# A change to a kernel

A Trainium2 kernel in raw Bass. Each change is traced through the code before it is run; then its result is given, and at the end why.

## The inputs

The reference program's inputs, by name, type and shape:

~~~text
L0_attn_x: float32 [8, 1024, 128]
L0_attn_ln1_g: float32 [128]
L0_attn_ln1_b: float32 [128]
L0_attn_Wq: float32 [128, 1024]
L0_attn_Wk: float32 [128, 1024]
L0_attn_Wv: float32 [128, 1024]
L0_attn_Wo: float32 [1024, 128]
L0_attn_ln2_g: float32 [128]
L0_attn_ln2_b: float32 [128]
L0_attn_Wf1: float32 [128, 512]
L0_attn_Wf2: float32 [512, 128]
L0_ffn_ln1_g: float32 [128]
L0_ffn_ln1_b: float32 [128]
L0_ffn_w1: float32 [512, 128]
L0_ffn_b1: float32 [512]
L0_ffn_ln2_g: float32 [512]
L0_ffn_ln2_b: float32 [512]
L0_ffn_w2: float32 [128, 512]
L0_ffn_b2: float32 [128]
L1_attn_norm_w: float32 [128]
L1_attn_Wq: float32 [128, 128]
L1_attn_Wk: float32 [128, 64]
L1_attn_Wv: float32 [128, 64]
L1_attn_Wo: float32 [128, 128]
L1_attn_gate: float32 []
L1_attn_log_temperature: float32 []
L1_ffn_q_node_w: float32 [15, 128]
L1_ffn_q_node_b: float32 [15]
L1_ffn_q_w1: float32 [16, 128, 64]
L1_ffn_q_b1: float32 [16, 64]
L1_ffn_q_w2: float32 [16, 64, 128]
L1_ffn_q_b2: float32 [16, 128]
L1_ffn_k_node_w: float32 [15, 128]
L1_ffn_k_node_b: float32 [15]
L1_ffn_k_w1: float32 [16, 128, 64]
L1_ffn_k_b1: float32 [16, 64]
L1_ffn_k_w2: float32 [16, 64, 128]
L1_ffn_k_b2: float32 [16, 128]
L1_ffn_v_node_w: float32 [15, 128]
L1_ffn_v_node_b: float32 [15]
L1_ffn_v_w1: float32 [16, 128, 64]
L1_ffn_v_b1: float32 [16, 64]
L1_ffn_v_w2: float32 [16, 64, 128]
L1_ffn_v_b2: float32 [16, 128]
~~~

## The kernel

This version passes the check below. Parts that the changes do not touch are left out, as marked.

~~~python
from contextlib import ExitStack
import numpy as np
import concourse.bass as bass
from concourse import mybir
F32 = mybir.dt.float32
F32R = mybir.dt.float32r
BF16 = mybir.dt.bfloat16
I32 = mybir.dt.int32
ALU = mybir.AluOpType
ACT = mybir.ActivationFunctionType
AX = mybir.AxisListType
P = 128
NBANK = 8
PRIMED = 1
class Groups:
    def __init__(self, names, before, undrained=(0,) * NBANK, held=(), held_banks=()):
        self.undrained = undrained
        self.slot, count = {}, [0] * NBANK
        rings = {False: [k for k in range(NBANK) if k not in held_banks], True: list(held_banks)}
        turn = {False: 0, True: 0}
        for name in names:
            own = name[0] in held
            k = rings[own][turn[own] % len(rings[own])]
            turn[own] += 1
            self.slot[name] = (k, count[k])
            count[k] += 1
        self.before, self.per = list(before), count
    def after(self, rounds):
        return [b + rounds * p for b, p in zip(self.before, self.per)]
    def filled(self, name, i):
        k, u = self.slot[name]
        return i * self.per[k] + (self.before[k] + u + 1)
    def free(self, name, i):
        k, u = self.slot[name]
        return i * self.per[k] + (self.before[k] - self.undrained[k] + u + PRIMED)
    def drained(self, name, i):
        return self.free(name, i) + 1
def build(nc, t):
    ctx = ExitStack()
    with ctx:
        bank = [ctx.enter_context(nc.psum_tensor(f"bank{k}", [P, 512], F32)) for k in range(NBANK)]
        filled = [ctx.enter_context(nc.semaphore(f"filled{k}")) for k in range(NBANK)]
        drained = [ctx.enter_context(nc.semaphore(f"drained{k}")) for k in range(NBANK)]
        ident = ctx.enter_context(nc.sbuf_tensor("ident", [P, P], F32))
        last = phase_a(nc, t, ctx, bank, filled, drained, ident)
        phase_b(nc, t, ctx, bank, filled, drained, last, ident)
def round_of_phase_a(NM, NF, NS, NQ, PAIRS):
    steps = [("wo",)]
    steps += [(kind, m) for kind in "qk" for m in range(NM)]
    for n in range(NS * NQ + 4):
        if n == 0:
            steps += [("v", 0, h) for h in range(2)] + [("kt", 0, h) for h in range(2)]
        if n % NQ == 0 and n < NS * NQ:
            steps.append(("kbd", n // NQ))
        if n % NQ == 2 and n // NQ + 1 < NS:
            steps += [("v", n // NQ + 1, h) for h in range(2)] + [("kt", n // NQ + 1, h) for h in range(2)]
        if n < NS * NQ:
            steps.append(("sc", n))
        if 0 <= n - 2 < NS * NQ:
            steps.append(("av", n - 2))
            if (n - 2) % NQ == NQ - 1:
                steps += [("st", (n - 2) // NQ, r) for r in range(len(PAIRS))]
        if 0 <= n - 4 and (n - 4) % 2 == 1:
            steps.append(("tr", (n - 4) // 2))
    steps.append(("x1T",))
    tail = {("q", 5): [("x2T",)], ("k", 7): [("f1", m) for m in range(NF)], ("sc", 1): [("f2",)],
            ("sc", 7): [("x3T",)], ("sc", 8): [("w1", 0), ("w1", 1)], ("sc", 9): [("w1", 2), ("w1", 3)],
            ("sc", 13): [("hT", m) for m in range(NF)], ("av", 12): [("w2",)]}
    out = []
    for st in steps:
        out.append(st)
        out += tail.get(st, [])
    return out
def phase_a(nc, t, ctx, bank, filled, drained, ident):
    NB, T, D = t["L0_attn_x"].shape
    H, DH, NS = 16, 64, 4
    HF = t["L0_attn_Wf1"].shape[1]
    NC, NG, NM, NF, NQ = T // P, NB // NS, H * DH // P, HF // P, H // 4
    N = NS * P
    W = DH + 1
    ROUND = 12582912.0
    PAIRS = [(0, 3), (3, 6), (6, 8)]
    ROUNDS = NG * NC
    steps = round_of_phase_a(NM, NF, NS, NQ, PAIRS)
    blocks = [(kind, m) for kind in "qk" for m in range(NM)]
    TAIL = ("wo", "x2T", "f1", "f2", "x3T", "w1", "hT", "w2")
    NOBANK = ("kbd",)
    KBD_ORDER = [(0, 0), (1, 0), (0, 1), (1, 1)] + [(s, half) for s in range(2, NS) for half in range(2)]
    setup = Groups([("wsum", 0), ("wsum", 1), ("wT", 0), ("wT", 1)], [0] * NBANK)
    first = Groups([("x1T",)], setup.after(1), setup.after(1))
    body = Groups([st for st in steps if st[0] not in NOBANK], first.after(1), setup.after(1))
    final = Groups([st for st in steps if st[0] in TAIL], body.after(ROUNDS), setup.after(1))
    with ExitStack() as stack:
        sb = lambda name, shape, dt=F32: stack.enter_context(nc.sbuf_tensor(name, shape, dt))
        sem = lambda name: ctx.enter_context(nc.semaphore(name))
# ... lines 96 to 99 left out
        wo = sb("wo", [P, NM, D])
# ... lines 101 to 108 left out
        xs = sb("xs", [P, NS, D])
        xr = sb("xr", [P, NS, D])
        xn = sb("xn", [P, NS, D])
        hT = sb("hT", [P, N])
# ... lines 113 to 115 left out
        QT = sb("QT", [P, NM, N])
        KT = sb("KT", [P, NM, N])
        KBD = sb("KBD", [P, 2, NM, 2, P])
        Ktok = sb("Ktok", [P, 2, H * DH])
        V = sb("V", [P, 2, NM, 2, 2 * W])
        S = sb("S", [P, NS, NM, 2 * W])
        PT = sb("PT", [P, 4, 4, P])
        AO = sb("AO", [P, 2, H * DH])
        rden = sb("rden", [P, 4, 4])
        x1 = sb("x1", [P, NS, D])
        x01 = sb("x01", [P, NS, D])
        xn2 = sb("xn2", [P, NS, D])
        xa = sb("xa", [P, NS, D])
        xo = sb("xo", [P, NS, D])
        hT2 = sb("hT2", [P, N])
        GT = sb("GT", [P, NF, N])
        hb = sb("hb", [P, NS, HF])
        bst = sb("bst", [P, 2, NS, 6])
        mv = sb("mv", [P, 2, NS, 2])
        rs = sb("rs", [P, 2, 4, NS])
        pad = sb("pad", [P, 1])
        prime = sb("prime", [P, NBANK + 2])
        w1raw, w2raw = hb[:, 0, :], hb[:, 1, :]
        wabs = rs[:, 1, 3, 0:4]
        wqkv_raw = QT[:, :, :].rearrange("p m n -> p (m n)")[:, 0:3 * H * DH].rearrange("p (w n) -> p w n", w=3)
        w_loaded, w2_loaded = sem("w_loaded"), sem("w2_loaded")
        wabs_ready, wq_ready, wT_ready = sem("wabs_ready"), sem("wq_ready"), sem("wT_ready")
        zeroed, split_w = sem("zeroed"), sem("split_w")
        x_loaded, x_used = sem("x_loaded"), sem("x_used")
        xn_ready, xn2_ready = sem("xn_ready"), sem("xn2_ready")
        hhi_ready, hlo_ready = sem("hhi_ready"), sem("hlo_ready")
        exp_ready, phi_ready = sem("exp_ready"), sem("phi_ready")
        kbd_ready = sem("kbd_ready")
        state_ready = sem("state_ready")
        hact_ready, hn_ready = sem("hact_ready"), sem("hn_ready")
        xo_ready, xo_stored, xo_free = sem("xo_ready"), sem("xo_stored"), sem("xo_free")
        dve_step = sem("dve_step")
        block = stack.enter_context(nc.Block())
        def tile_of(ap, g, c):
            return ap.rearrange("b (c p) d -> p b c d", p=P)[:, bass.ds(g * NS, NS), bass.ds(c, 1), :] \
                .rearrange("p b c d -> p (b c) d")
        @block.sync
        def _(sp):
            for dst, src in ((w1raw.rearrange("p (m d) -> p m d", m=NF), t["L0_ffn_w1"].rearrange("(m p) d -> p m d", p=P)),
                             (w2raw, t["L0_ffn_w2"]), (ident[:, :], t["c_ident"]), (mask[:, :], t["c_mask"])):
                sp.dma_start(dst, src).then_inc(w_loaded, 16)
            for n, name in enumerate(("L0_attn_Wq", "L0_attn_Wk", "L0_attn_Wv")):
                sp.dma_start(wqkv_raw[:, n, :], t[name]).then_inc(w2_loaded, 16)
            for n, name in enumerate(("L0_attn_ln1_g", "L0_attn_ln1_b", "L0_attn_ln2_g", "L0_attn_ln2_b", "L0_ffn_ln1_g", "L0_ffn_ln1_b")):
                sp.dma_start(lng[:, n:n + 1], t[name].rearrange("(p a) -> p a", a=1)).then_inc(w2_loaded, 16)
            for n, name in enumerate(("L0_ffn_ln2_g", "L0_ffn_ln2_b")):
                for m in range(NF):
                    sp.dma_start(hln[:, n, m:m + 1], t[name][m * P:(m + 1) * P].rearrange("(p a) -> p a", a=1)).then_inc(w2_loaded, 16)
            sp.dma_start(wo[:, :, :], t["L0_attn_Wo"].rearrange("(m p) d -> p m d", p=P)).then_inc(w2_loaded, 16)
            sp.dma_start(wf1[:, :], t["L0_attn_Wf1"]).then_inc(w2_loaded, 16)
            sp.dma_start(wf2[:, :, :], t["L0_attn_Wf2"].rearrange("(m p) d -> p m d", p=P)).then_inc(w2_loaded, 16)
            sp.dma_start(b1r[:, :], t["L0_ffn_b1"].rearrange("(a n) -> a n", a=1).broadcast_to([P, HF])).then_inc(w2_loaded, 16)
            sp.dma_start(b2r[:, :], t["L0_ffn_b2"].rearrange("(a n) -> a n", a=1).broadcast_to([P, D])).then_inc(w2_loaded, 16)
            with sp.Fori(0, NG) as g:
                with sp.Fori(0, NC) as c:
                    i = g * NC + c
                    sp.wait_ge(x_used, i + PRIMED)
                    sp.dma_start(xs[:, :, :], tile_of(t["L0_attn_x"], g, c)).then_inc(x_loaded, 16)
            sp.wait_ge(x_used, ROUNDS + PRIMED)
            sp.dma_start(xs[:, :, :], tile_of(t["L0_attn_x"], 0, 0)).then_inc(x_loaded, 16)
        W2_DMAS = 3 + 6 + 2 * NF + 3 + 2
        @block.gpsimd
        def _(pool):
            for n, primed in enumerate(drained + [x_used, xo_free]):
                pool.memset(prime[:, n:n + 1], 0.0).then_inc(primed, PRIMED)
            pool.memset(ones[:, :], 1.0).then_inc(zeroed, 1)
            pool.memset(KBD[:, :, :, :, :], 0.0).then_inc(zeroed, 1)
            pool.memset(S[:, :, :, :], 0.0).then_inc(zeroed, 1)
            pool.memset(xr[:, :, :], 0.0).then_inc(zeroed, 1)
            pool.memset(V[:, :, :, 0, W:2 * W], 0.0).then_inc(zeroed, 1)
            pool.memset(V[:, :, :, 1, 0:W], 0.0).then_inc(zeroed, 1)
            pool.memset(V[:, :, :, 0, DH:W], 1.0).then_inc(zeroed, 1)
            pool.memset(V[:, :, :, 1, 2 * W - 1:2 * W], 1.0).then_inc(zeroed, 1)
            pool.wait_ge(zeroed, 8)
            def low_part(n):
                pool.wait_ge(hhi_ready, n * 2 + 2)
                pool.tensor_tensor(hlo[:, :], hT[:, :], hhi[:, :].bitcast(F32), ALU.subtract).then_inc(hlo_ready, 1)
            low_part(0)
            with pool.Fori(0, ROUNDS) as i:
                for s, half in KBD_ORDER:
                    if s == 0:
                        name = ("k", 4 * half + 3)
                        pool.wait_ge(drained[body.slot[name][0]], body.drained(name, i))
                    if s >= 2 and half == 0:
                        name = ("sc", (s - 1) * NQ - 1)
                        pool.wait_ge(filled[body.slot[name][0]], body.filled(name, i))
                    ms = slice(4 * half, 4 * half + 4)
                    for h in range(2):
                        r = slice(h * DH, (h + 1) * DH)
                        pool.tensor_tensor(KBD[r, s % 2, ms, h, :], KT[r, ms, s * P:(s + 1) * P],
                                           KBD[r, s % 2, ms, 1 - h, :], ALU.add).then_inc(kbd_ready, 1)
                low_part(i + 1)
                pool.wait_ge(xo_ready, i + 1)
                pool.dma_start(t["x_mid"][bass.ds(i, 1), :, :].rearrange("a p n -> (a p) n"),
                               xo[:, :, :].rearrange("p s d -> p (s d)")).then_inc(xo_stored, 16)
                pool.wait_ge(xo_stored, i * 16 + 16)
                pool.sem_inc(xo_free, 1)
            pool.wait_ge(xo_ready, ROUNDS + 1)
            pool.dma_start(t["x_mid"][ROUNDS, :, :], xo[:, :, :].rearrange("p s d -> p (s d)")).then_inc(xo_stored, 16)
            pool.wait_ge(xo_stored, 16 * (ROUNDS + 1))
        @block.scalar
        def _(act):
            act.wait_ge(w_loaded, 64)
            act.activation(tmp[:, 0, :], w1raw, ACT.Abs, accum_out=wabs[:, 0:1]).then_inc(wabs_ready, 1)
            act.activation(tmp[:, 1, :], w2raw, ACT.Abs, accum_out=wabs[:, 1:2]).then_inc(wabs_ready, 1)
            act.wait_ge(zeroed, 8)
            act.wait_ge(w2_loaded, 16 * W2_DMAS)
            def run(steps, grp, i):
                def full(name):
                    act.wait_ge(filled[grp.slot[name][0]], grp.filled(name, i))
                    return bank[grp.slot[name][0]]
                def freed(name, ins):
                    ins.then_inc(drained[grp.slot[name][0]], 1)
                def affine(name, out, k):
                    return act.activation(out, full(name)[:, :], ACT.Identity, scale=lng[:, 2 * k:2 * k + 1], bias=lng[:, 2 * k + 1:2 * k + 2])
                for st in steps:
                    kind = st[0]
                    if kind == "x1T":
                        affine(st, hT[:, :], 0).then_inc(hhi_ready, 1)
                        freed(st, affine(st, hhi[:, :], 0))
                        act.wait_ge(drained[grp.slot[st][0]], grp.drained(st, i))
                        act.sem_inc(hhi_ready, 1)
                    elif kind in ("x2T", "x3T"):
                        freed(st, affine(st, hT2[:, :], 1 if kind == "x2T" else 2))
                    elif kind in "qk":
# ... lines 246 to 249 left out
                        if n >= 4:
                            if n % 2 == 0:
                                act.wait_ge(phi_ready, i * NM + (n // 2 - 1))
                            else:
                                act.wait_ge(drained[grp.slot[blocks[n - 4]][0]], grp.drained(blocks[n - 4], i))
                        act.activation(tmp[:, n % 4, :], ps[:, :], ACT.Exp).then_inc(exp_ready, 1)
                        if n % 2 == 0:
# ... lines 257 to 272 left out
                    elif kind == "w1":
                        act.wait_ge(drained[grp.slot[st][0]], grp.drained(st, i))
                        act.activation(hb[:, st[1], :], hb[:, st[1], :], ACT.Gelu).then_inc(hact_ready, 1)
                    elif kind == "hT":
# ... lines 277 to 279 left out
            with act.Fori(0, ROUNDS) as i:
                run(steps, body, i)
            run([st for st in steps if st[0] in TAIL], final, 0)
        @block.vector
        def _(dve):
            count, base = [0], [0]
            def step(ins):
                count[0] += 1
                ins.then_inc(dve_step, 1)
                return count[0]
            def settle(n=None):
                dve.wait_ge(dve_step, base[0] + (count[0] if n is None else n))
            def do(ins):
                step(ins)
                settle()
            def layernorm(src, dst, ready, k):
                for s in range(NS):
                    n = step(dve.bn_stats(bst[:, k, s, :], src[:, s, :]))
                    yield
                settle(n)
                dve.memset(pad[:, :], 0.0)
                for s in range(NS):
                    n = step(dve.bn_aggr(mv[:, k, s, :], bst[:, k, s, :]))
                yield
                y, u, x = rs[:, k, 0, :], rs[:, k, 1, :], rs[:, k, 3, :]
                settle(n)
                n = step(dve.tensor_scalar(x, mv[:, k, :, 1], 1e-5, None, ALU.add))
                yield
                settle(n)
                n = step(dve.tensor_scalar(u.bitcast(I32), x.bitcast(I32), 1, None, ALU.logical_shift_right))
                yield
                settle(n)
                n = step(dve.tensor_scalar(y.bitcast(I32), u.bitcast(I32), -1.0, float(0x5F3759DF), ALU.mult, ALU.add))
                yield
                for _ in range(3):
                    settle(n)
                    n = step(dve.tensor_tensor(u, y, y, ALU.mult))
                    yield
                    settle(n)
                    n = step(dve.scalar_tensor_tensor(u, u, -0.5, x, ALU.mult, ALU.mult))
                    yield
                    settle(n)
                    n = step(dve.scalar_tensor_tensor(y, u, 1.5, y, ALU.add, ALU.mult))
                    yield
                settle(n)
                for s in range(NS):
                    ins = dve.tensor_scalar(dst[:, s, :], src[:, s, :], mv[:, k, s, 0:1], y[:, s:s + 1], ALU.subtract, ALU.mult)
                    if s < NS - 1 or ready is None:
                        n = step(ins)
                    else:
                        ins.then_inc(ready, 1)
                    yield
                if ready is None:
                    settle(n)
            dve.wait_ge(w_loaded, 64)
            for j, wraw in enumerate((w1raw, w2raw)):
                k = setup.slot[("wsum", j)][0]
                dve.wait_ge(filled[k], setup.filled(("wsum", j), 0))
                sc, inv = rs[:, 1, 2, 2 * j:2 * j + 1], rs[:, 1, 2, 2 * j + 1:2 * j + 2]
                do(dve.tensor_scalar(sc, bank[k][:, 0:1], 1.0 / (HF * D), 1e-5, ALU.mult, ALU.max))
                do(dve.reciprocal(sc, sc))
                do(dve.reciprocal(inv, sc))
                q = tmp[:, j, :]
                do(dve.tensor_scalar(q, wraw, sc, 2.0, ALU.mult, ALU.min))
                do(dve.tensor_scalar(q, q, -2.0, ROUND, ALU.max, ALU.add))
                do(dve.tensor_scalar(q, q, ROUND, 1.0, ALU.subtract, ALU.min))
                do(dve.tensor_scalar(q, q, -1.0, inv, ALU.max, ALU.mult))
                do(dve.tensor_tensor(q, q, wraw, ALU.subtract))
                dve.tensor_tensor(q, wraw, q, ALU.add).then_inc(wq_ready, 1)
                k = setup.slot[("wT", j)][0]
                dve.wait_ge(filled[k], setup.filled(("wT", j), 0))
                dst = w1T[:, :] if j == 0 else w2T[:, :, :].rearrange("p m d -> p (m d)")
                dve.tensor_copy(dst, bank[k][:, :]).then_inc(wT_ready, 1)
            dve.wait_ge(wT_ready, 2)
            dve.wait_ge(w2_loaded, 16 * W2_DMAS)
# ... lines 355 to 360 left out
            def run(steps, grp, i, late):
                weaving = [iter(()), iter(())]
                turn = [0]
                def weave(n):
                    for _ in range(n):
                        turn[0] = 1 - turn[0]
                        if next(weaving[turn[0]], True):
                            next(weaving[1 - turn[0]], None)
                def finish(lane=0):
                    for _ in weaving[lane]:
                        pass
                def full(name):
                    dve.wait_ge(filled[grp.slot[name][0]], grp.filled(name, i))
                    return bank[grp.slot[name][0]]
                def written(name):
                    dve.wait_ge(drained[grp.slot[name][0]], grp.drained(name, i))
                def freed(name, ins):
                    ins.then_inc(drained[grp.slot[name][0]], 1)
                def after_wo():
                    yield from layernorm(x1, xn2, xn2_ready, 1)
                def after_f2():
                    yield from layernorm(x01, xa, None, 1)
                    yield from layernorm(xa, xn2, xn2_ready, 1)
                def after_w1():
                    dve.wait_ge(hact_ready, late * NS + NS)
                    yield from layernorm(hb, hb, hn_ready, 1)
                def after_w2():
                    n = step(dve.tensor_tensor(x1[:, :, :], xa[:, :, :], x1[:, :, :], ALU.add))
                    yield
                    settle(n)
                    dve.wait_ge(xo_free, late + PRIMED)
                    yield from layernorm(x1, xo, xo_ready, 1)
                def next_tile():
                    dve.wait_ge(x_loaded, i * 16 + 32)
                    yield from layernorm(xs, xn, xn_ready, 0)
                tokens = lambda ap: ap[:, :].rearrange("p (s d) -> p s d", d=D)
                for st in steps:
                    kind = st[0]
                    if kind == "wo":
                        ps = full(st)
                        freed(st, dve.tensor_tensor(x1[:, :, :], xr[:, :, :], tokens(ps), ALU.add))
                        written(st)
                        step(dve.tensor_tensor(x01[:, :, :], xr[:, :, :], x1[:, :, :], ALU.add))
                        if grp is body:
                            settle()
                            dve.tensor_copy(xr[:, :, :], xs[:, :, :]).then_inc(x_used, 1)
                        weaving[0] = after_wo()
                    elif kind in ("x2T", "x3T"):
                        finish()
                    elif kind == "x1T":
                        finish(1)
                    elif kind in "qk":
                        n = st[1] + NM * (kind == "k")
                        e, dst = tmp[:, n % 4, :], (QT if kind == "q" else KT)[:, st[1], :]
                        if n % 2 == 0:
                            written(st)
                            dve.scalar_tensor_tensor(dst, e, 1.0, dst, ALU.min, ALU.add).then_inc(phi_ready, 1)
                        else:
                            dve.wait_ge(exp_ready, i * (2 * NM) + (n + 1))
# ... lines 420 to 432 left out
                    elif kind == "av":
# ... lines 434 to 443 left out
                        freed(st, dve.tensor_tensor(AO[:, s % 2, q * 256:(q + 1) * 256].rearrange("p (h d) -> p h d", d=DH),
                                                    ps[:, :, 0:DH], r.unsqueeze(2).broadcast_to([P, 4, DH]), ALU.mult))
                        weave(3)
                    elif kind == "st":
                        _, s, r = st
                        a, b = PAIRS[r]
                        ps = full(st)[:, 0:(b - a) * 2 * W].rearrange("p (m w) -> p m w", w=2 * W)
                        for h in range(2):
                            rows, cols = slice(h * DH, (h + 1) * DH), slice(h * W, (h + 1) * W)
                            ins = dve.tensor_tensor(S[rows, s, a:b, cols], S[rows, s, a:b, cols], ps[rows, :, cols], ALU.add)
                        freed(st, ins)
                        weave(1)
                    elif kind == "f2":
                        ps = full(st)
                        freed(st, dve.tensor_tensor(x01[:, :, :], x01[:, :, :], tokens(ps), ALU.add))
                        written(st)
                        weaving[0] = after_f2()
                    elif kind == "w1":
                        ps = full(st)
                        freed(st, dve.tensor_tensor(hb[:, st[1], :], ps[:, :], b1r[:, :], ALU.add))
                        if st[1] == NS - 1:
                            weaving[0] = after_w1()
                    elif kind == "hT" and st[1] == 0:
                        finish()
                    elif kind == "w2":
                        ps = full(st)
                        freed(st, dve.tensor_tensor(x1[:, :, :], tokens(ps), b2r[:, :].unsqueeze(1).broadcast_to([P, NS, D]), ALU.add))
                        written(st)
                        weaving[0] = after_w2()
                finish()
                dve.wait_ge(xo_ready, late + 1)
                if grp is body:
                    written(("st", NS - 1, len(PAIRS) - 1))
            LN = 2 * NS + 12 + NS - 1
            DVE_ROUND = 6 * LN + 1 + 2 + 2 * NS * NQ + NM
            base[0], count[0] = 0, setup_steps
            dve.wait_ge(x_loaded, 16)
            for _ in layernorm(xs, xn, xn_ready, 0):
                pass
            setup_steps = count[0]
            with dve.Fori(0, NG) as g:
                dve.memset(S[0:DH, :, :, 0:W], 0.0).then_inc(state_ready, 1)
                dve.memset(S[DH:P, :, :, W:2 * W], 0.0).then_inc(state_ready, 1)
                dve.wait_ge(state_ready, g * 2 + 2)
                dve.memset(pad[:, :], 0.0)
                with dve.Fori(0, NC) as c:
                    i = g * NC + c
                    base[0], count[0] = i * DVE_ROUND + setup_steps, 0
                    run(steps, body, i, i)
                    assert count[0] == DVE_ROUND, count[0]
# ... lines 494 to 496 left out
        def _(pe):
# ... lines 498 to 510 left out
            pe.wait_ge(split_w, 1)
            def run(steps, grp, i, g, late, tile):
                def take(name):
                    k = grp.slot[name][0]
                    pe.wait_ge(drained[k], grp.free(name, i))
                    return bank[k]
                def fill(name, ins):
                    ins.then_inc(filled[grp.slot[name][0]], 1)
                def ready(name):
                    k = grp.slot[name][0]
                    pe.wait_ge(drained[k], grp.drained(name, i))
                def transposes(name, x):
                    ps = take(name)
                    for s in range(NS):
                        ins = pe.transpose(ps[:, s * P:(s + 1) * P], x[:, s, :], ident[:, :])
                    fill(name, ins)
                for st in steps:
# ... lines 528 to 560 left out
                    elif kind == "kbd":
                        s = st[1]
                        pe.wait_ge(kbd_ready, i * (4 * NS) + 2 * (KBD_ORDER.index((s, 0)) + 1))
                        if s == 0:
                            pe.wait_ge(state_ready, g * 2 + 2)
                    elif kind == "sc":
                        n = st[1]
                        s, q = n // NQ, n % NQ
                        if q == NQ // 2:
                            pe.wait_ge(kbd_ready, i * (4 * NS) + 2 * (KBD_ORDER.index((s, 1)) + 1))
                        ps = take(st)
                        for h in range(4):
# ... lines 573 to 607 left out
                    elif kind in ("x2T", "x3T"):
                        pe.wait_ge(xn2_ready, late * 2 + (1 if kind == "x2T" else 2))
                        transposes(st, xn2)
                        ready(st)
# ... lines 612 to 627 left out
                    elif kind == "hT":
                        m = st[1]
                        if m == 0:
                            pe.wait_ge(hn_ready, late + 1)
                        ps = take(st)
                        for s in range(NS):
# ... lines 634 to 644 left out
def phase_b(nc, t, ctx, bank, filled, drained, last, ident):
    NB, T, D = t["L0_attn_x"].shape
    NC = T // P
    NH, KV, HD = 4, 2, 32
    SIDE = t["x_mid"].shape[2] // D
    NT, NL, LW = 3, 16, 64
    NM = NL * LW // P
    HC = NC // 2
    TREES = "qkv"
    units = [(j, h) for j in range(NC) for h in range(NH)]
    NU = len(units)
    def pieces(j):
        return [(a, min(4, j + 1 - a)) for a in range(0, j + 1, 4)]
# ... lines 658 to 700 left out
    before, undrained = last
    pre = Groups([("pre", 0), ("pre", 1)], before, undrained)
    gb = Groups(order, pre.after(1), [a + b for a, b in zip(undrained, pre.per)], held=("av", "o"), held_banks=(6, 7))
    tgroups = [st for st in attn1 if st[0] == "t"]
    tindex = {st: n for n, st in enumerate(tgroups)}
    NTG = len(tgroups)
    SOFT = 1.0 / np.sqrt(np.float32(D))
    with ExitStack() as stack:
        sb = lambda name, shape, dt=F32: stack.enter_context(nc.sbuf_tensor("b_" + name, shape, dt))
        sem = lambda name: ctx.enter_context(nc.semaphore("b_" + name))
        wqkv = sb("wqkv", [P, 2 * D])
        wo = sb("wo", [P, D])
# ... lines 713 to 726 left out
        X = sb("X", [P, NC, D])
        Y = sb("Y", [P, NC, D])
        O = sb("O", [P, NC, D])
        xn = sb("xn", [P, NC, D])
        hT = sb("hT", [P, T])
        sq = sb("sq", [P, NC, 6 * HD])
        QN = sb("QN", [P, NC, 6, HD])
        QS = sb("QS", [P, NC, NH, 4, HD])
        KS = sb("KS", [P, NC, KV, 4, HD])
        QST = sb("QST", [P, NC, NH, P], F32R)
        KST = sb("KST", [P, KV, T], F32R)
        V = sb("V", [P, NC, 96])
        Pb = sb("Pb", [P, 3, T])
        PTb = sb("PTb", [P, 4, 4, P])
        AO = sb("AO", [P, 2, D])
        AOT = sb("AOT", [P, T])
# ... lines 743 to 750 left out
        F = sb("F", [P, 2, T])
# ... lines 752 to 756 left out
        mv = sb("mv", [P, NC, 2])
        rs = sb("rs", [P, 4, 48])
        w_loaded, zeroed, pre_ready = sem("w_loaded"), sem("zeroed"), sem("pre_ready")
        x_loaded, x_used = sem("x_loaded"), sem("x_used")
# ... lines 761 to 787 left out
        def _(sp):
            sp.wait_ge(zeroed, 5)
            for dst, src in loads:
                sp.dma_start(dst, src).then_inc(w_loaded, 16)
            with sp.Fori(0, NB // SIDE) as g:
                with sp.Fori(0, SIDE) as s:
                    sp.wait_ge(x_used, g * (2 * SIDE) + s * 2 + PRIMED)
                    sp.dma_start(X[:, :, :], t["x_mid"][bass.ds(g * NC + 1, NC), :, bass.ds(s * D, D)]
                                 .rearrange("c p d -> p c d")).then_inc(x_loaded, 16)
        @block.gpsimd
        def _(pool):
            for n, primed in enumerate((x_used, out_free)):
                pool.memset(prime[:, n:n + 1], 0.0).then_inc(primed, PRIMED)
            pool.memset(nwraw[:, :], 0.0).then_inc(zeroed, 1)
            pool.memset(nthr[:, :], 0.0).then_inc(zeroed, 1)
# ... lines 803 to 812 left out
        def full(eng, name, b):
            k = gb.slot[name][0]
            eng.wait_ge(filled[k], gb.filled(name, b))
            return bank[k]
        def freed(name, ins):
            ins.then_inc(drained[gb.slot[name][0]], 1)
        def evacuated(eng, name, b):
            eng.wait_ge(drained[gb.slot[name][0]], gb.drained(name, b))
        @block.scalar
        def _(act):
# ... lines 823 to 826 left out
            with act.Fori(0, NB) as b:
# ... lines 828 to 840 left out
                for u, (j, h) in enumerate(units):
# ... lines 842 to 845 left out
                    for r, (a, n) in enumerate(pieces(j)):
                        ps = full(act, ("s", u, a), b)
                        act.activation(Pb[:, u % 3, a * P:(a + n) * P], ps[:, 0:n * P], ACT.Exp, scale=scal[:, 2:3], bias=nb[:, u % 4:u % 4 + 1],
                                       accum_out=sums[:, j % 2, h, r:r + 1]).then_inc(drained[gb.slot[("s", u, a)][0]], 1)
                for f in range(2):
                    ps = full(act, ("yT", f), b)
# ... lines 852 to 863 left out
                for j in range(NC):
# ... lines 865 to 867 left out
                    for a in range(2):
                        ps = full(act, ("S", j, a), b)
                        act.activation(Pb[:, j % 3, a * 512:(a + 1) * 512], ps[:, :], ACT.Exp, scale=float(SOFT), bias=nb[:, j % 4:j % 4 + 1],
                                       accum_out=sums[:, j // 4, j % 4, a:a + 1]).then_inc(drained[gb.slot[("S", j, a)][0]], 1)
        @block.vector
        def _(dve):
            count, base = [0], [0]
            def step(ins):
                count[0] += 1
                ins.then_inc(dve_step, 1)
            def settle():
                dve.wait_ge(dve_step, base[0] + count[0])
            def do(ins):
                step(ins)
                settle()
            def rsqrt(x, n):
                y, u = rs[:, 0, 0:n], rs[:, 1, 0:n]
                do(dve.tensor_scalar(u.bitcast(I32), x.bitcast(I32), 1, None, ALU.logical_shift_right))
                do(dve.tensor_scalar(y.bitcast(I32), u.bitcast(I32), -1.0, float(0x5F3759DF), ALU.mult, ALU.add))
                for _ in range(3):
                    do(dve.tensor_tensor(u, y, y, ALU.mult))
                    do(dve.scalar_tensor_tensor(u, u, -0.5, x, ALU.mult, ALU.mult))
                    do(dve.scalar_tensor_tensor(y, u, 1.5, y, ALU.add, ALU.mult))
                return y
            def stats(src, cs):
                for c in cs:
                    step(dve.bn_stats(bst[:, c, :], src[:, c, :]))
                settle()
                dve.memset(pad[:, :], 0.0)
                for c in cs:
                    step(dve.bn_aggr(mv[:, c, :], bst[:, c, :]))
                settle()
            def layernorm(src, dst, cs, ready):
                cs = list(cs)
                stats(src, cs)
                do(dve.tensor_scalar(rs[:, 3, 0:len(cs)], mv[:, cs[0]:cs[-1] + 1, 1], 1e-5, None, ALU.add))
                y = rsqrt(rs[:, 3, 0:len(cs)], len(cs))
                for n, c in enumerate(cs):
                    ins = dve.tensor_scalar(dst[:, c, :], src[:, c, :], mv[:, c, 0:1], y[:, n:n + 1], ALU.subtract, ALU.mult)
                    if n < len(cs) - 1:
                        step(ins)
                    else:
                        ins.then_inc(ready, 1)
            dve.wait_ge(w_loaded, 16 * len(loads))
            dve.tensor_scalar(nthr[:, 0:1], nthr[:, 0:1], -1.0, None, ALU.mult).then_inc(dve_step, 1)
            for dst, src in ((maskw[:, :, :], wide_maskw), (path[:, :], wide_path), (causal[:, :], wide_causal), (identb[:, :], ident[:, :])):
                dve.tensor_copy(dst, src).then_inc(pre_ready, 1)
            for n, (dst, rows) in enumerate(((nwT[:, :], 96), (b1[:, :], NT * NM))):
                k = pre.slot[("pre", n)][0]
                dve.wait_ge(filled[k], pre.filled(("pre", n), 0))
                dve.tensor_copy(dst, bank[k][:, 0:rows]).then_inc(pre_ready, 1)
            dve.wait_ge(pre_ready, 7)
            dve.wait_ge(zeroed, 5)
            dve.wait_ge(dve_step, 1)
            PER = 299
            with dve.Fori(0, NB) as b:
# ... lines 924 to 960 left out
                for st in attn1:
                    if st[0] == "s":
# ... lines 963 to 966 left out
                        if u >= 4 and a == 0:
                            dve.wait_ge(drained[gb.slot[("s", u - 4, pieces(units[u - 4][0])[-1][0])][0]],
                                        gb.drained(("s", u - 4, pieces(units[u - 4][0])[-1][0]), b))
                        do(dve.tensor_reduce(mx[:, u % 4, a // 4:a // 4 + 1], ps[:, 0:n * P], AX.X, ALU.max))
                        if a == pieces(j)[-1][0]:
# ... lines 972 to 974 left out
                            else:
                                dve.tensor_scalar(nb[:, u % 4:u % 4 + 1], mx[:, u % 4, 0:1], scal[:, 3:4], None, ALU.mult).then_inc(nb_ready, 1)
                    elif st[0] == "t":
                        n = tindex[st]
# ... lines 979 to 983 left out
                    elif st[0] == "av" and units[st[1]][1] == NH - 1:
                        j = units[st[1]][0]
                        u = st[1]
                        last = ("s", u, pieces(j)[-1][0])
                        dve.wait_ge(drained[gb.slot[last][0]], gb.drained(last, b))
                        r = rsum[:, j % 2, :]
                        if len(pieces(j)) == 2:
# ... lines 991 to 1004 left out
                for a in range(2):
                    ps = full(dve, ("wo", a), b)[:, :].rearrange("p (c d) -> p c d", d=D)
                    cs = slice(a * HC, (a + 1) * HC)
                    freed(("wo", a), dve.scalar_tensor_tensor(Y[:, cs, :], ps, scal[:, 0:1], X[:, cs, :], ALU.mult, ALU.add))
                    evacuated(dve, ("wo", a), b)
                    dve.tensor_tensor(Y[:, cs, :], Y[:, cs, :], X[:, cs, :], ALU.add).then_inc(x_used, 1)
                    dve.wait_ge(x_used, b * 2 + (a + 1 + PRIMED))
                    layernorm(Y, Y, range(a * HC, (a + 1) * HC), y_ready)
                for f in range(2):
                    ps = full(dve, ("nd", f), b)
                    freed(("nd", f), dve.tensor_scalar(Dm[:, :], ps[0:96, :], nthr[:, 0:1], nthr[:, 1:2], ALU.is_ge, ALU.subtract))
                    for k in range(NT):
                        ps = full(dve, ("o", f, k), b)
                        dst = F[:, k, f * 512:(f + 1) * 512] if k < 2 else FvT[:, :]
                        freed(("o", f, k), dve.tensor_copy(dst, ps[:, :]))
                dve.wait_ge(out_free, b + PRIMED)
                for st in attn2:
                    j = st[1]
                    if st[0] == "S":
# ... lines 1024 to 1028 left out
                        if a:
                            do(dve.tensor_scalar(mx[:, j % 4, 0:1], mx[:, j % 4, 0:1], mx[:, j % 4, 1:2], None, ALU.max))
                            dve.tensor_scalar(nb[:, j % 4:j % 4 + 1], mx[:, j % 4, 0:1], -float(SOFT), None, ALU.mult).then_inc(nb2_ready, 1)
                    elif st[0] == "T":
                        a = st[2]
# ... lines 1034 to 1049 left out
        def _(pe):
            pe.wait_ge(w_loaded, 16 * len(loads))
            for n, (src, rows) in enumerate(((nwraw, 96), (b1raw, NT * NM))):
                k = pre.slot[("pre", n)][0]
                pe.transpose(bank[k][:, 0:rows], src[:, :], ident[0:rows, 0:rows]).then_inc(filled[k], 1)
            pe.wait_ge(pre_ready, 7)
            pe.wait_ge(zeroed, 5)
            with pe.Fori(0, NB) as b:
                def take(name):
                    k = gb.slot[name][0]
                    pe.wait_ge(drained[k], gb.free(name, b))
                    return bank[k]
                def fill(name, ins):
                    ins.then_inc(filled[gb.slot[name][0]], 1)
                def ready(name):
                    evacuated(pe, name, b)
# ... lines 1066 to 1093 left out
                for st in attn1:
# ... lines 1095 to 1111 left out
                    elif st[0] == "av":
# ... lines 1113 to 1121 left out
                        if h == NH - 1:
                            pe.wait_ge(av_done, b * NU + (u + 1))
                            pe.nop().then_inc(filled[gb.slot[("av", j)][0]], 1)
                    else:
                        j = st[1]
# ... lines 1127 to 1198 left out
def tree_constants(trees=3, depth=4, width=64):
    BIG = 2.0 ** 100
# ... lines 1201 to 1223 left out
def kernel(**inputs):
# ... lines 1225 to 1232 left out
    for name, a in arrays.items():
        t[name] = nc.dram_tensor(name, a.shape, mybir.dt.from_np(a.dtype), kind="ExternalInput").ap()
    shape = arrays["L0_attn_x"].shape
    t["out"] = nc.dram_tensor("out", shape, F32, kind="ExternalOutput").ap()
    t["x_mid"] = nc.dram_tensor("x_mid", (shape[0] * shape[1] // (4 * P) + 1, P, 4 * shape[2]), F32, kind="Internal").ap()
# ... lines 1238 to 1240 left out
~~~

## The check

Each version is built for the chip and then run in the instruction-level simulator with its race detector on. The run must end, and the outputs must be finite and agree with the reference within bounds. A version can fail by a data race, a semaphore race, a deadlock, NaN or inf, wrong values, a read of memory that it has not written, or a refusal by the build. The simulator fills memory that was never written with NaN and refuses most reads of bytes that still belong to an earlier tile.

## Change 1, to the kernel above

~~~diff
--- before.py
+++ after.py
@@ -44,16 +44,28 @@
         ident = ctx.enter_context(nc.sbuf_tensor("ident", [P, P], F32))
         last = phase_a(nc, t, ctx, bank, filled, drained, ident)
         phase_b(nc, t, ctx, bank, filled, drained, last, ident)
+RSQRT_STEPS = 10
+def rsqrt_steps(dve, y, u, x):
+    return [lambda: dve.tensor_scalar(u.bitcast(I32), x.bitcast(I32), 1, None, ALU.logical_shift_right),
+            lambda: dve.tensor_scalar(y.bitcast(I32), u.bitcast(I32), -1.0, float(0x5F1FFFF9), ALU.mult, ALU.add),
+            lambda: dve.tensor_tensor(u, y, y, ALU.mult),
+            lambda: dve.scalar_tensor_tensor(u, u, -0.703952253, x, ALU.mult, ALU.mult),
+            lambda: dve.scalar_tensor_tensor(y, u, 0.703952253 * 2.38924456, y, ALU.add, ALU.mult),
+            lambda: dve.tensor_tensor(u, y, y, ALU.mult),
+            lambda: dve.tensor_tensor(u, u, x, ALU.mult),
+            lambda: dve.scalar_tensor_tensor(u, u, -10.0 / 3.0, u, ALU.add, ALU.mult),
+            lambda: dve.tensor_scalar(u, u, 0.375, 1.875, ALU.mult, ALU.add),
+            lambda: dve.tensor_tensor(y, y, u, ALU.mult)]
 def round_of_phase_a(NM, NF, NS, NQ, PAIRS):
     steps = [("wo",)]
     steps += [(kind, m) for kind in "qk" for m in range(NM)]
     for n in range(NS * NQ + 4):
         if n == 0:
-            steps += [("v", 0, h) for h in range(2)] + [("kt", 0, h) for h in range(2)]
+            steps += [("kt", 0, h) for h in range(2)]
         if n % NQ == 0 and n < NS * NQ:
             steps.append(("kbd", n // NQ))
         if n % NQ == 2 and n // NQ + 1 < NS:
-            steps += [("v", n // NQ + 1, h) for h in range(2)] + [("kt", n // NQ + 1, h) for h in range(2)]
+            steps += [(kind, n // NQ + 1, h) for kind in ("v", "kt")[n < NQ:] for h in range(2)]
         if n < NS * NQ:
             steps.append(("sc", n))
         if 0 <= n - 2 < NS * NQ:
@@ -63,9 +75,10 @@
         if 0 <= n - 4 and (n - 4) % 2 == 1:
             steps.append(("tr", (n - 4) // 2))
     steps.append(("x1T",))
-    tail = {("q", 5): [("x2T",)], ("k", 7): [("f1", m) for m in range(NF)], ("sc", 1): [("f2",)],
-            ("sc", 7): [("x3T",)], ("sc", 8): [("w1", 0), ("w1", 1)], ("sc", 9): [("w1", 2), ("w1", 3)],
-            ("sc", 13): [("hT", m) for m in range(NF)], ("av", 12): [("w2",)]}
+    tail = {("q", 2): [("v", 0, 0)], ("q", 4): [("v", 0, 1)], ("q", 6): [("v", 1, 0)], ("k", 0): [("v", 1, 1)],
+            ("k", 2): [("x2T",)], ("k", 7): [("f1", m) for m in range(NF)], ("sc", 1): [("f2",)],
+            ("sc", 6): [("x3T",)], ("sc", 7): [("w1", 0), ("w1", 1)], ("sc", 8): [("w1", 2), ("w1", 3)],
+            ("sc", 12): [("hT", m) for m in range(NF)], ("sc", 13): [("w2",)]}
     out = []
     for st in steps:
         out.append(st)
@@ -146,6 +159,7 @@
         hhi_ready, hlo_ready = sem("hhi_ready"), sem("hlo_ready")
         exp_ready, phi_ready = sem("exp_ready"), sem("phi_ready")
         kbd_ready = sem("kbd_ready")
+        x01_ready = sem("x01_ready")
         state_ready = sem("state_ready")
         hact_ready, hn_ready = sem("hact_ready"), sem("hn_ready")
         xo_ready, xo_stored, xo_free = sem("xo_ready"), sem("xo_stored"), sem("xo_free")
@@ -196,7 +210,14 @@
                 pool.wait_ge(hhi_ready, n * 2 + 2)
                 pool.tensor_tensor(hlo[:, :], hT[:, :], hhi[:, :].bitcast(F32), ALU.subtract).then_inc(hlo_ready, 1)
             low_part(0)
+            def sums_of_residuals(grp, i):
+                pool.wait_ge(drained[grp.slot[("wo",)][0]], grp.drained(("wo",), i))
+                pool.tensor_tensor(x01[:, :, :], xr[:, :, :], x1[:, :, :], ALU.add).then_inc(x01_ready, 1)
             with pool.Fori(0, ROUNDS) as i:
+                sums_of_residuals(body, i)
+                pool.wait_ge(x01_ready, i + 1)
+                pool.tensor_copy(xr[:, :, :], xs[:, :, :]).then_inc(x_used, 1)
+                pool.wait_ge(x_used, i + (PRIMED + 1))
                 for s, half in KBD_ORDER:
                     if s == 0:
                         name = ("k", 4 * half + 3)
@@ -209,12 +230,14 @@
                         r = slice(h * DH, (h + 1) * DH)
                         pool.tensor_tensor(KBD[r, s % 2, ms, h, :], KT[r, ms, s * P:(s + 1) * P],
                                            KBD[r, s % 2, ms, 1 - h, :], ALU.add).then_inc(kbd_ready, 1)
+                pool.wait_ge(kbd_ready, i * (4 * NS) + 4 * NS)
                 low_part(i + 1)
                 pool.wait_ge(xo_ready, i + 1)
                 pool.dma_start(t["x_mid"][bass.ds(i, 1), :, :].rearrange("a p n -> (a p) n"),
                                xo[:, :, :].rearrange("p s d -> p (s d)")).then_inc(xo_stored, 16)
                 pool.wait_ge(xo_stored, i * 16 + 16)
                 pool.sem_inc(xo_free, 1)
+            sums_of_residuals(final, 0)
             pool.wait_ge(xo_ready, ROUNDS + 1)
             pool.dma_start(t["x_mid"][ROUNDS, :, :], xo[:, :, :].rearrange("p s d -> p (s d)")).then_inc(xo_stored, 16)
             pool.wait_ge(xo_stored, 16 * (ROUNDS + 1))
@@ -292,7 +315,7 @@
             def do(ins):
                 step(ins)
                 settle()
-            def layernorm(src, dst, ready, k):
+            def stats(src, k):
                 for s in range(NS):
                     n = step(dve.bn_stats(bst[:, k, s, :], src[:, s, :]))
                     yield
@@ -301,36 +324,28 @@
                 for s in range(NS):
                     n = step(dve.bn_aggr(mv[:, k, s, :], bst[:, k, s, :]))
                 yield
-                y, u, x = rs[:, k, 0, :], rs[:, k, 1, :], rs[:, k, 3, :]
                 settle(n)
-                n = step(dve.tensor_scalar(x, mv[:, k, :, 1], 1e-5, None, ALU.add))
+            def rstds(var, k, out):
+                y, u, x = rs[:, k, out, :], rs[:, k, 1, :], rs[:, k, 3, :]
+                n = step(dve.tensor_scalar(x, var, 1e-5, None, ALU.add))
                 yield
-                settle(n)
-                n = step(dve.tensor_scalar(u.bitcast(I32), x.bitcast(I32), 1, None, ALU.logical_shift_right))
-                yield
-                settle(n)
-                n = step(dve.tensor_scalar(y.bitcast(I32), u.bitcast(I32), -1.0, float(0x5F3759DF), ALU.mult, ALU.add))
-                yield
-                for _ in range(3):
+                for ins in rsqrt_steps(dve, y, u, x):
                     settle(n)
-                    n = step(dve.tensor_tensor(u, y, y, ALU.mult))
-                    yield
-                    settle(n)
-                    n = step(dve.scalar_tensor_tensor(u, u, -0.5, x, ALU.mult, ALU.mult))
-                    yield
-                    settle(n)
-                    n = step(dve.scalar_tensor_tensor(y, u, 1.5, y, ALU.add, ALU.mult))
+                    n = step(ins())
                     yield
                 settle(n)
+            def normalise(src, dst, k, out, ready):
                 for s in range(NS):
-                    ins = dve.tensor_scalar(dst[:, s, :], src[:, s, :], mv[:, k, s, 0:1], y[:, s:s + 1], ALU.subtract, ALU.mult)
+                    ins = dve.tensor_scalar(dst[:, s, :], src[:, s, :], mv[:, k, s, 0:1], rs[:, k, out, s:s + 1], ALU.subtract, ALU.mult)
                     if s < NS - 1 or ready is None:
-                        n = step(ins)
+                        step(ins)
                     else:
                         ins.then_inc(ready, 1)
                     yield
-                if ready is None:
-                    settle(n)
+            def layernorm(src, dst, ready, k):
+                yield from stats(src, k)
+                yield from rstds(mv[:, k, :, 1], k, 0)
+                yield from normalise(src, dst, k, 0, ready)
             dve.wait_ge(w_loaded, 64)
             for j, wraw in enumerate((w1raw, w2raw)):
                 k = setup.slot[("wsum", j)][0]
@@ -379,12 +394,26 @@
                 def after_wo():
                     yield from layernorm(x1, xn2, xn2_ready, 1)
                 def after_f2():
-                    yield from layernorm(x01, xa, None, 1)
-                    yield from layernorm(xa, xn2, xn2_ready, 1)
+                    yield from stats(x01, 1)
+                    yield from rstds(mv[:, 1, :, 1], 1, 0)
+                    r, r2, u = rs[:, 1, 0, :], rs[:, 1, 2, :], rs[:, 1, 1, :]
+                    n = step(dve.tensor_tensor(u, r, r, ALU.mult))
+                    yield
+                    settle(n)
+                    n = step(dve.tensor_tensor(u, u, mv[:, 1, :, 1], ALU.mult))
+                    yield
+                    settle(n)
+                    yield from rstds(u, 1, 2)
+                    n = step(dve.tensor_tensor(r2, r2, r, ALU.mult))
+                    yield
+                    settle(n)
+                    yield from normalise(x01, xn2, 1, 2, xn2_ready)
+                    yield from normalise(x01, xa, 1, 0, None)
                 def after_w1():
                     dve.wait_ge(hact_ready, late * NS + NS)
                     yield from layernorm(hb, hb, hn_ready, 1)
                 def after_w2():
+                    settle()
                     n = step(dve.tensor_tensor(x1[:, :, :], xa[:, :, :], x1[:, :, :], ALU.add))
                     yield
                     settle(n)
@@ -398,12 +427,9 @@
                     kind = st[0]
                     if kind == "wo":
                         ps = full(st)
+                        dve.wait_ge(x_used, late + PRIMED)
                         freed(st, dve.tensor_tensor(x1[:, :, :], xr[:, :, :], tokens(ps), ALU.add))
                         written(st)
-                        step(dve.tensor_tensor(x01[:, :, :], xr[:, :, :], x1[:, :, :], ALU.add))
-                        if grp is body:
-                            settle()
-                            dve.tensor_copy(xr[:, :, :], xs[:, :, :]).then_inc(x_used, 1)
                         weaving[0] = after_wo()
                     elif kind in ("x2T", "x3T"):
                         finish()
@@ -455,6 +481,7 @@
                         weave(1)
                     elif kind == "f2":
                         ps = full(st)
+                        dve.wait_ge(x01_ready, late + 1)
                         freed(st, dve.tensor_tensor(x01[:, :, :], x01[:, :, :], tokens(ps), ALU.add))
                         written(st)
                         weaving[0] = after_f2()
@@ -474,8 +501,9 @@
                 dve.wait_ge(xo_ready, late + 1)
                 if grp is body:
                     written(("st", NS - 1, len(PAIRS) - 1))
-            LN = 2 * NS + 12 + NS - 1
-            DVE_ROUND = 6 * LN + 1 + 2 + 2 * NS * NQ + NM
+            RSTD = 1 + RSQRT_STEPS
+            LN = 2 * NS + RSTD + NS - 1
+            DVE_ROUND = 5 * LN + (RSTD + 3 + NS) + 1 + 2 * NS * NQ + NM
             base[0], count[0] = 0, setup_steps
             dve.wait_ge(x_loaded, 16)
             for _ in layernorm(xs, xn, xn_ready, 0):
~~~

### Trace

1. Hunks in diff order.
   - `rsqrt_steps` is new: ten DVE operations on `y`, `u`, `x`.
   - In `round_of_phase_a`, "v" for s=0,1 moves into the q/k steps, and x2T, x3T, w1, hT and w2 move.
   - Semaphore `x01_ready` is new.
   - Pool gains `sums_of_residuals` (reads `xr`, `x1`; writes `x01`), the copy `xs` to `xr` with `x_used`, a `kbd_ready` wait, and a final call.
   - DVE `layernorm` is split into `stats`, `rstds` and `normalise`.
   - `after_f2` computes both norms from one set of statistics, and `after_w2` gains `settle()`.
   - "wo" loses the x01 add and the copy and gains an `x_used` wait. "f2" gains an `x01_ready` wait.
   - `LN` and `DVE_ROUND` change.

2. Is every group still emitted once? `for kind in ("v", "kt")[n < NQ:]` slices the tuple. At n=2 it is `[1:]`, giving kt 1. At n=6 and n=10 it is `[0:]`, giving v and kt for s=2 and s=3. The tail adds (v,0,0), (v,0,1), (v,1,0), (v,1,1) after q2, q4, q6, k0. Eight v and eight kt groups remain, each once. `Groups` numbers slots from this same list for all engines, so take, fill and drain counts move together. The number of groups per round is unchanged.

3. Can the early v for s=0,1 overwrite V still in use? V has two halves, last read in the previous round by av and st of s=2 and s=3. PE issues those before x1T and before the next round's q steps. The evacuation code for v is left out, but any evacuation that follows its `filled` follows a later PE matmul. The Trainium skill, on TensorE matmul, states that MATMULs start and complete in program order, so the old reads are complete by then. For v 2 at n=6, av 3 and st 0 were emitted at n=5, as before.

4. Do the moved tail steps keep their producers first?
   - x2T after k2 precedes f1 after k7; f2 follows sc1, x3T follows sc6.
   - w1 follows sc7 and sc8, hT follows sc12, w2 follows sc13.
   - At x2T and x3T DVE calls `finish()`, so `xn2_ready` is issued before PE's result is required.
   - At hT m=0 `finish()` drains `after_w1`, whose `hact_ready` wait of late·4+4 needs the four w1 Gelus, earlier in ACT's list.
   - Lane 0 is empty whenever it is assigned again.

   No engine waits on a later step in the printed lines.

5. DVE count. `rstds` issues 1+10 = 11 steps. `layernorm` issues 4+4+11+3 = 22 with a ready semaphore, which equals `LN = 8 + 11 + 3`. `after_f2` issues 8, 11, 2, 11, 1, 3 and 4, that is 40. The formula gives LN + (11+3+4) = 22+18 = 40. The four others (wo, w1, w2, next tile) make 88, and `after_w2` adds 1. The remaining 32+8 terms are unchanged. Since x01's step left "wo", the former `+ 1 + 2` is correctly reduced: one came from the None norm, one from x01, one from w2. The assertion holds at 169.

6. Arithmetic. The first step gives u = -c·y²·x and y = (u + c·2.38924456)·y with c = 0.703952253, a tuned Newton step with matching magic constant. Then t = x·y², u = (t - 10/3)·t, u = 0.375u + 1.875, which is (15 - 10t + 3t²)/8. That is the cubic-order correction, so an error near 1e-3 falls to about 1e-9 before rounding. The fp32 rounding of the integer seed loses about 7 low bits, harmless here. For the double norm, the second variance is var·r² with mean zero; `rstds(u, 1, 2)` gives its rsqrt and r2·r is the total scale. `x` is formed from `u` before `u` is overwritten, with a settle between.

7. Do the rs rows survive? Row 0 holds r, row 2 holds r2, rows 1 and 3 are scratch. r is read by the product with r2 and by the xa normalise, and `rstds(...,2)` writes rows 1, 2, 3 only. `wabs` and the scale words in rows 2 and 3 belong to setup. Lane 1 uses k=0, disjoint.

8. The xa normalise no longer settles. Its reader is `after_w2`, whose first action is `settle()` on all steps issued. Before that, `after_w1` rewrites mv and rs only after `settle(n)` on its last bn_stats, a cumulative count that includes the xa steps. Closed.

9. Pool's x01. It waits for `drained` of wo, incremented by the DVE write of `x1` itself, so `x1` has landed. Is old x01 still being read? The previous round's reads by the xa normalise were covered by `settle()` in `after_w2`; the xn2 normalise went through `xn2_ready` to PE. Both precede the new wo. DVE modifies x01 at f2 after `wait_ge(x01_ready, late + 1)`: 1 in round 0, i+1 later. The final call supplies ROUNDS+1; `late` in the final call is left out.
   DVE next writes x1 at w2, after that f2 wait, so Pool's read is finished.

10. Pool's xr. The copy waits `x01_ready` ≥ i+1, so Pool's own read is done, and DVE's read was ended by `drained`. DVE's next wo waits `x_used` ≥ late+1: in round 0 the priming meets it, in round i the i earlier copies do. In round 0 xr is the memset zero, behind `zeroed` 8.

11. Pool reads xs with no `x_loaded` wait: is tile i present? DVE waits 16 before round 0, and `next_tile` in round i-1 waits (i-1)·16+32 = 16(i+1), before wo of round i. Pool waits on that wo, so the order is transitive. In the other direction, SP overwrites xs at i+1 only with `x_used` ≥ i+2, from the copy. DVE's last xs normalise increments `xn_ready`; PE's x1T precedes the filling of wo, so that read too is behind it.

12. Could Pool's late position deadlock? Pool round i-1 ends after `xo_ready` i and its store; DVE gives `xo_ready` in its own round i-1. Then round i's sum needs only wo. `next_tile` waits on SP, which waits on that copy, already free of later DVE work. The `kbd_ready` wait of 16i+16 matches 8 entries times 2 increments. SP's last wait, ROUNDS+1, is met.

13. Legality: Pool's new operands are SBUF fp32 with equal shapes, no PSUM. The new DVE operations work on fp32 tensors, the first two of `rsqrt_steps` through `I32` bitcasts, with inputs from partition 0. No new buffer is allocated; one semaphore is.

14. Lines for v, kt, the weaving schedule and the final base are left out, so they cannot be checked. The riskiest new access is Pool's copy of `xs` with no `x_loaded` wait, closed by the DVE `x_loaded` wait ahead of the wo drain. The printed lines give no fault, and the forecast is a pass.

Verdict before the run: it passes the check (chance of passing: 84 in 100).

### Result

The version passed the check.

## Why change 1 passed

A near version failed with a data race:

~~~text
RaceCondition: Serialization hazard (Pool instruction with Q7 core 4 reading SBUF partitions 64-79 then Pool instruction with Q7 core 0 reading SBUF partitions 64-79): the earlier instruction is Pool instruction #26 and engine Pool is only synchronized with Pool instructions through #25 when the current instruction issues; two Q7 cores both reading, or both writing, the same 16 SBUF partitions at the same time can corrupt data and hang the Pool engine (seen on trn2 hardware). Make the Pool engine wait for the earlier instruction's completion before it issues the current one.
Earlier instruction:
[cut]
~~~

From that version to this one:

~~~diff
--- before.py
+++ after.py
@@ -218,4 +218,5 @@
                 pool.wait_ge(x01_ready, i + 1)
                 pool.tensor_copy(xr[:, :, :], xs[:, :, :]).then_inc(x_used, 1)
+                pool.wait_ge(x_used, i + (PRIMED + 1))
                 for s, half in KBD_ORDER:
                     if s == 0:
@@ -230,4 +231,5 @@
                         pool.tensor_tensor(KBD[r, s % 2, ms, h, :], KT[r, ms, s * P:(s + 1) * P],
                                            KBD[r, s % 2, ms, 1 - h, :], ALU.add).then_inc(kbd_ready, 1)
+                pool.wait_ge(kbd_ready, i * (4 * NS) + 4 * NS)
                 low_part(i + 1)
                 pool.wait_ge(xo_ready, i + 1)
~~~

The rule comes from the message. Two Q7 cores must not both read the same 16 SBUF partitions at once, and cores are counted from the operand's start partition.

The easiest place to break is after the new `pool.tensor_copy(xr[:, :, :], xs[:, :, :])`. It starts at partition 0, so core 4 reads 64-79. The KBD add with h=1 uses `r` = 64:128, so core 0 reads 64-79. The `drained` wait between them follows the evacuation of a "k" group and does not show that the copy has finished. `pool.wait_ge(x_used, i + (PRIMED + 1))` does: priming gives 1 and the i+1 copies give the rest.

Without that line, the near version reported core 4, then core 0, on 64-79. The message prints no code, so #26 is likely the copy and #25 the x01 add closed by `x01_ready`.

The other added wait, `kbd_ready` at 16i+16, guards the opposite order, KBD adds and then full-width `low_part`. There the passing kernel was already covered. PE waits for kbd_ready 16i+16 before the s=3 scores at q=2, x1T comes later, and ACT then raises the `hhi_ready` that `low_part` awaits. Removing only that wait was not run.

On a chip. No chip run of this version is shown, and a pass in the simulator leaves that open.

The trace in hindsight. The forecast was right. No single step decided it; steps 9 to 12 closed the Pool data order and the counts, but none asked whether Q7 cores of neighbouring Pool instructions overlap. Step 10 closed the copy against DVE and Pool's own x01 read without the KBD adds after it. Step 12 used `kbd_ready` only as a count, 8 times 2, and step 14 named the missing `x_loaded` wait as the main risk. Step 14 rested on left-out v, kt and weaving lines, as did step 3 for the V evacuation and step 9 for the final `late`. The pass settles these doubts for the simulator only.

To carry over. When full-width work moves onto Pool beside operands starting at partition 64, map the Q7 cores of each pair of Pool instructions, neighbouring or not, from their start partitions. Find the completion wait or explicit drain that separates any two different cores both reading, or both writing, the same 16 partitions.
